# A change to a kernel

A Trainium2 kernel in raw Bass. Each change is traced through the code before it is run; then its result is given, and at the end why.

## The inputs

The reference program's inputs, by name, type and shape:

~~~text
x: float32 [32, 64, 128]
ctx_1024: float32 [32, 1601, 128]
mask_BxS2_ik0: int32 [32, 1601]
mask_1x1xSxS2_bk1: bool [1, 1, 64, 1601]
mask_BxSxS2_bk1: bool [32, 64, 1601]
L0_xattn_Wq: float32 [128, 128]
L0_xattn_bq: float32 [128]
L0_xattn_Wk: float32 [128, 128]
L0_xattn_bk: float32 [128]
L0_xattn_Wv: float32 [128, 128]
L0_xattn_bv: float32 [128]
L0_attn_W_to: float32 [64, 128]
L0_attn_log_decay: float32 [32]
L0_attn_frequencies: float32 [32]
L0_attn_W_from: float32 [128, 64]
L0_attn_ln1_g: float32 [128]
L0_attn_ln1_b: float32 [128]
L0_attn_ln3_g: float32 [128]
L0_attn_ln3_b: float32 [128]
L0_attn_W_ffn1: float32 [512, 128]
L0_attn_b_ffn1: float32 [512]
L0_attn_W_ffn2: float32 [128, 512]
L0_attn_b_ffn2: float32 [128]
L0_ffn_Wg: float32 [128, 16]
L0_ffn_w1: float32 [16, 128, 512]
L0_ffn_w2: float32 [16, 512, 128]
L1_xattn_Wq: float32 [128, 128]
L1_attn_W_attn: float32 [128, 256]
L1_attn_b_attn: float32 [256]
L1_attn_W_k2: float32 [128, 128]
L1_attn_b_k2: float32 [128]
L1_attn_W_proj: float32 [128, 128]
L1_attn_b_proj: float32 [128]
L1_ffn_uzman_embeddings: float32 [8, 128]
L1_ffn_W1: float32 [8, 128, 512]
L1_ffn_b1: float32 [8, 512]
L1_ffn_W2: float32 [8, 512, 128]
L1_ffn_b2: float32 [8, 128]
L1_ffn_onbellek_durumu: float32 [8]
L2_xattn_W_q: float32 [128, 128]
L2_xattn_W_k: float32 [128, 128]
L2_xattn_W_v: float32 [128, 128]
L2_xattn_W_o: float32 [128, 128]
L2_attn_W_in: float32 [512, 128]
L2_attn_conv_w: float32 [256, 1, 4]
L2_attn_conv_b: float32 [256]
L2_attn_W_x: float32 [96, 256]
L2_attn_W_dt: float32 [256, 64]
L2_attn_b_dt: float32 [256]
L2_attn_log_A: float32 [256, 16]
L2_attn_D_param: float32 [256]
L2_attn_W_out: float32 [128, 256]
L2_attn_ln_w: float32 [128]
L2_attn_ln_b: float32 [128]
L2_ffn_W_base: float32 [128, 128]
L2_ffn_b_base: float32 [128]
L2_ffn_Wd1: float32 [8, 128, 32]
L2_ffn_bd1: float32 [8, 32]
L2_ffn_Wd2: float32 [8, 32, 128]
L2_ffn_bd2: float32 [8, 128]
L2_ffn_Wa_down: float32 [8, 128, 64]
L2_ffn_ba_down: float32 [8, 64]
L2_ffn_Wa_up: float32 [8, 64, 128]
L2_ffn_ba_up: float32 [8, 128]
L3_xattn_Wq: float32 [128, 128]
L3_xattn_bq: float32 [128]
L3_xattn_Wk: float32 [128, 128]
L3_xattn_bk: float32 [128]
L3_xattn_Wv: float32 [128, 128]
L3_xattn_bv: float32 [128]
L3_attn_w_qkv: float32 [384, 128]
L3_attn_w_out: float32 [128, 128]
L3_ffn_w_gate: float32 [352, 128]
L3_ffn_w_up: float32 [352, 128]
L3_ffn_w_down: float32 [128, 352]
~~~

## The kernel

This version passes the check below. Parts that the changes do not touch are left out, as marked.

~~~python
from contextlib import ExitStack
import numpy as np
import concourse.bass as bass
from concourse import mybir
F32 = mybir.dt.float32
BF16 = mybir.dt.bfloat16
I32 = mybir.dt.int32
U32 = mybir.dt.uint32
U8 = mybir.dt.uint8
ALU = mybir.AluOpType
ACT = mybir.ActivationFunctionType
AX = mybir.AxisListType
P = 128
B, S, D = 32, 64, 128
TOK = B * S
# ... lines 16 to 23 left out
class Steps:
    def __init__(self, sem, *parts):
        self.sem, self.where, self.order, self.next = sem, {}, [], 0
        base = 0
        for times, names, *copies in parts:
            for i, n in enumerate(names):
                assert n not in self.where, n
                self.where[n] = (base + i + 1, len(names))
            self.order += names * times
            base += times * len(names)
    def at(self, name, t=0):
        first, per = self.where[name]
        return self.sem, t * per + first
    def before(self, name, t, rounds=1):
        first, per = self.where[name]
        assert first - rounds * per >= 1, name
        return self.sem, t * per + (first - rounds * per)
    def did(self, name):
        assert self.order[self.next] == name, (self.order[self.next], name)
        self.next += 1
        return self.sem
class RoundSteps(Steps):
# ... lines 46 to 58 left out
    def did(self, name):
        sem, amount = self.inc(name)
        assert amount == 1, name
        return sem
# ... lines 63 to 81 left out
        self.core, self.nc, self.name, self.ctx = core, core.nc, name, ExitStack()
# ... lines 83 to 90 left out
    def sem(self, name):
        return self.ctx.enter_context(self.nc.semaphore(f"{self.name}_{name}"))
# ... lines 93 to 100 left out
        self.V = [name(n) for n in LN_STEPS_V + ["T2"] * turned]
# ... lines 102 to 108 left out
def ln_vector(c, dve, V, A, PE, tp, n=None):
# ... lines 110 to 123 left out
        at = slice(4 * i, 4 * i + 4)
# ... lines 125 to 145 left out
def ln_scalar(c, act, V, A, PE, tp, n=None):
# ... lines 147 to 180 left out
def ln_tensor(c, pe, V, A, PE, tp, n=None):
# ... lines 182 to 195 left out
        block = s.block()
        @block.sync
        def _(sp):
            sp.dma_start(c.x[:, :, :], a["x"].rearrange("(t p) d -> p t d", p=P)).then_inc(loaded, 16)
            sp.dma_start(c.ident[:, :], a["c_ident"]).then_inc(loaded, 16)
            sp.wait_ge(loaded, 32)
        @block.vector
        def _(dve):
            nc.vector.memset(c.eps[:, :], EPS).then_inc(eps_set, 1)
            dve.wait_ge(eps_set, 1)
# ... lines 206 to 208 left out
        block = s.block()
        @block.sync
        def _(sp):
            sp.dma_start(c.a["out"].rearrange("(t p) d -> p t d", p=P), c.x[:, :, :]).then_inc(stored, 16)
            sp.wait_ge(stored, 16)
# ... lines 214 to 245 left out
        V = RoundSteps(s.sem("vector_steps"), LN_V + [f"q{i}" for i in range(4)] + ["qbk", "xbv"],
                       [f"ctxT1{g}" for g in range(NG)] + ["oT"] + [f"pT{g}" for g in V_PT] + ["x", "rinv", "o"] +
                       ["masked", "nmax"])
# ... lines 249 to 255 left out
        block = s.block()
# ... lines 257 to 296 left out
        def _(pool):
            pool.wait_ge(*A.at("qk3"))
            def body(r, u, third):
                if not kind(r)[2]:
                    return
                if kind(r)[0]:
                    pool.wait_ge(*PE.at("scores", r - 2))
                if not indicated:
                    pool.wait_ge(mask_in[u], 32 * third + 32)
                    if kind(r)[1]:
                        pool.wait_ge(*A.at("shift", r - 1))
                nc.gpsimd.tensor_copy(qk1[:, u, :], qkT[:, bass.ds(P * r, P)]).then_inc(tile_made, 1)
                if not indicated:
                    nc.gpsimd.tensor_scalar(out_[:, :], mask[:, u, :], 0.0, None, ALU.is_equal).then_inc(out_made, 1)
            rounds(pool, body)
# ... lines 312 to 479 left out
def causal_cross_attention(c, name):
    with Stage(c, name) as s:
        nc, a = c.nc, c.a
        G = NT // 4
# ... lines 484 to 496 left out
        V = Steps(s.sem("vector_steps"), (1, LN_V), (G, ["keysT", "q", "masked", "max", "less", "rows", "rinv", "probs",
                                                        "oT", "x"]))
        A = Steps(s.sem("scalar_steps"), (1, LN_A), (G, ["keys", "qk", "exp", "probsT"]))
        PE = Steps(s.sem("tensor_steps"), (1, LN_P), (G, ["keysT", "q", "qk", "scores", "probsT", "oT", "out"]))
# ... lines 501 to 503 left out
        block = s.block()
        @block.sync
        def _(sp):
            sp.dma_start(w[:, :], a[f"{name}_Wq"]).then_inc(loaded, 16)
            sp.dma_start(wT[:, :], a[f"{name}_WqT"]).then_inc(loaded, 16)
            sp.dma_start(mask[:, :], a["c_pair_causal"]).then_inc(loaded, 16)
            for b in (0, 1):
                src = a["ctx"].rearrange("(t b) k d -> b k t d", b=2)[b, 0:S, :, :]
                sp.dma_start(keys_all[S * b:S * b + S, :, :], src).then_inc(loaded, 16)
        @block.tensor
        def _(pe):
# ... lines 515 to 517 left out
            for g in range(0, G):
# ... lines 519 to 544 left out
        def _(dve):
            ln_vector(c, dve, V, A, PE, tp)
            for g in range(0, G):
# ... lines 548 to 570 left out
        def _(act):
            ln_scalar(c, act, V, A, PE, tp)
            act.wait_ge(loaded, 80)
            for g in range(0, G):
                act.wait_ge(*PE.before("oT", g))
                nc.scalar.copy(keys[:, :, :], keys_all[:, bass.ds(4 * g, 4), :]).then_inc(A.did("keys"), 1)
                act.wait_ge(*PE.at("qk", g))
                nc.scalar.copy(qk[:, :], pqk[:, :]).then_inc(A.did("qk"), 1)
                act.wait_ge(*V.at("less", g))
                nc.scalar.activation(sc[:, :, :], sc[:, :, :], ACT.Exp).then_inc(A.did("exp"), 1)
                act.wait_ge(*PE.at("probsT", g))
                nc.scalar.copy(probsT[:, :, :], four(tp[1])).then_inc(A.did("probsT"), 1)
def of(tag, *names):
    return [f"{tag}_{n}" for n in names]
def self_attention(c, name):
    G = NT // 4
# ... lines 587 to 590 left out
    def groups_in(p):
        u = p - 6 * ((p // 6))
        return [(GROUP[u], p // 6 + AHEAD)] if 0 <= p and p // 6 + AHEAD < G else []
# ... lines 594 to 598 left out
    with Stage(c, name) as s:
# ... lines 600 to 605 left out
        qT, kT = (s.sb(n, [P, G, 512]) for n in ("qT", "kT"))
# ... lines 607 to 610 left out
        V = Steps(s.sem("vector_steps"), (1, LN_V))
        A = Steps(s.sem("scalar_steps"), (1, LN_A))
        PE = Steps(s.sem("tensor_steps"), (1, LN_P))
# ... lines 614 to 616 left out
        block = s.block()
        @block.sync
        def _(sp):
            sp.dma_start(w[:, :, :], a[f"{name}_w"].rearrange("n p d -> p n d")).then_inc(loaded, 16)
            sp.dma_start(cos[:, :], a["c_cos"]).then_inc(loaded, 16)
            sp.dma_start(sin[:, :], a["c_sin"]).then_inc(loaded, 16)
            sp.dma_start(h.eight[:, :], a["c_eight_heads"]).then_inc(loaded, 16)
            sp.dma_start(swap[:, :], a["c_swap"]).then_inc(loaded, 16)
            sp.dma_start(wo[:, :], a[f"{name}_wo"]).then_inc(loaded, 16)
        @block.gpsimd
        def _(pool):
            nc.gpsimd.memset(v[:, :, :, DH], 1.0).then_inc(filled, 1)
            nc.gpsimd.memset(v_swapped[:, :, :, DH], 1.0).then_inc(filled, 1)
            pool.wait_ge(loaded, 96)
            def add(kind, g):
                pool.wait_ge(*h.large.read((kind + "0", g)))
                pool.wait_ge(*h.large.read((kind + "1", g)))
                nc.gpsimd.tensor_tensor((kT if kind == "k" else qT)[:, g, :], straight[kind][g % 2][:, :], turned[kind][g % 2][:, :],
                                        ALU.add).then_inc(added[kind], 1)
            def spread(p):
                pool.wait_ge(added["k"], p // 4 + 1)
                rows_spread(c, pool, h, p, kT[:, p // 4, P * (p % 4):P * (p % 4) + P])
            add("k", 0)
            add("q", 0)
            spread(0)
            spread(1)
            add("k", 1)
            add("q", 1)
            for p in range(2, J):
                spread(p)
                if p in (3, 9):
                    add("k", 2 + p // 6)
                if p in (5, 11):
                    add("q", 2 + p // 6)
# ... lines 651 to 770 left out
def two_step_attention(c, name):
    G = NT // 4
# ... lines 773 to 779 left out
    def groups_in(p):
        return [(GROUP[p - 8 * g + 8], g) for g in range(1, G) if 0 <= p - 8 * g + 8 < len(GROUP)]
# ... lines 782 to 788 left out
    with Stage(c, name) as s:
# ... lines 790 to 797 left out
        qT, kT, k2T = (s.sb(n, [P, G, 512]) for n in ("qT", "kT", "k2T"))
# ... lines 799 to 804 left out
        V = Steps(s.sem("vector_steps"), (1, LN_V))
        A = Steps(s.sem("scalar_steps"), (1, LN_A))
        PE = Steps(s.sem("tensor_steps"), (1, LN_P))
        tp = [h.turn[:, 0, :], h.turn[:, 1, :]]
        block = s.block()
        eights = lambda m: m.rearrange("p (h d) -> p h d", d=DH)
        @block.sync
        def _(sp):
            sp.dma_start(causal[:, :], a["c_causal"]).then_inc(loaded, 16)
            sp.dma_start(strict[:, :], a["c_strict"]).then_inc(loaded, 16)
            sp.dma_start(h.eight[:, :], a["c_eight_heads"]).then_inc(loaded, 16)
            sp.dma_start(w[:, :, :], a[f"{name}_w"].rearrange("n p d -> p n d")).then_inc(loaded, 16)
            sp.dma_start(bias[:, :], a[f"{name}_bias"]).then_inc(loaded, 16)
            sp.dma_start(wp[:, :], a[f"{name}_W_proj"]).then_inc(loaded, 16)
            sp.dma_start(bp[:, :], a[f"{name}_b_proj"].broadcast_to([P, D])).then_inc(loaded, 16)
            sp.dma_start(gate[:, :], a["c_gate"]).then_inc(loaded, 16)
            sp.dma_start(swap[:, :], a["c_swap"]).then_inc(loaded, 16)
            sp.dma_start(shift[:, :], a["c_shift"]).then_inc(loaded, 16)
# ... lines 823 to 998 left out
def spectral_layer(c, name):
    F2 = P
    with Stage(c, name) as s:
# ... lines 1002 to 1028 left out
        V = Steps(s.sem("vector_steps"),
# ... lines 1030 to 1032 left out
        A = Steps(s.sem("scalar_steps"), (1, ["omega", "decay", "sine", "half"] + n1.A + n2.A + ["u1", "u3"] + n3.A),
                  (4, [f"g{i}" for i in range(4)]))
        PE = Steps(s.sem("tensor_steps"), (1, n2.P + [f"u{i}" for i in range(4)]), (S, ["step"], 2),
# ... lines 1036 to 1039 left out
        block = s.block()
        @block.sync
        def _(sp):
            sp.dma_start(raw[:, 0:1], a[f"{name}_decay"]).then_inc(loaded, 16)
            sp.dma_start(raw[:, 1:2], a[f"{name}_freq"]).then_inc(loaded, 16)
            sp.dma_start(halves[:, :], a["c_halves"]).then_inc(loaded, 16)
            sp.dma_start(freq[:, :], a["c_freq"]).then_inc(loaded, 16)
            sp.dma_start(cols[:, :], a[f"{name}_cols"]).then_inc(loaded, 16)
            sp.dma_start(wto[:, :], a[f"{name}_W_toT"]).then_inc(loaded, 16)
            sp.dma_start(wfrom[:, :], a[f"{name}_W_fromT"]).then_inc(loaded, 16)
            sp.dma_start(w1[:, :], a[f"{name}_W1T"]).then_inc(loaded, 16)
            sp.dma_start(b1[:, :], a[f"{name}_b1"]).then_inc(loaded, 16)
            sp.dma_start(w2[:, :, :], a[f"{name}_W2T"].rearrange("(c p) d -> p c d", p=P)).then_inc(loaded, 16)
            sp.dma_start(b2[:, :], a[f"{name}_b2"].broadcast_to([P, D])).then_inc(loaded, 16)
        @block.tensor
        def _(pe):
# ... lines 1056 to 1065 left out
            for k in range(0, S // 2):
                for u in (0, 1):
                    t = 2 * k + u
                    pe.wait_ge(*V.before("clip", t))
# ... lines 1070 to 1084 left out
            for i in range(0, 4):
                for k in range(4):
                    pe.wait_ge(*(A.at(f"g{k - 2}", i) if k >= 2 else A.before(f"g{k + 2}", i)))
# ... lines 1088 to 1090 left out
                pe.wait_ge(*V.before("x", i))
# ... lines 1092 to 1149 left out
        def _(act):
            act.wait_ge(loaded, 176)
            nc.scalar.activation(omega[:, :], raw[:, 1:2], ACT.Tanh).then_inc(A.did("omega"), 1)
            nc.scalar.activation(decay[:, :], raw[:, 0:1], ACT.Sigmoid).then_inc(A.did("decay"), 1)
            act.wait_ge(*A.at("omega"))
            nc.scalar.activation(sine[:, :], omega[:, :], ACT.Sin, scale=0.1).then_inc(A.did("sine"), 1)
            nc.scalar.activation(half[:, :], omega[:, :], ACT.Sin, scale=0.05).then_inc(A.did("half"), 1)
            ln_scalar(c, act, V, A, PE, tp, n1)
            ln_scalar(c, act, V, A, PE, tp, n2)
            for i in (1, 3):
                act.wait_ge(*PE.at(f"u{i}"))
                nc.scalar.copy(uT[:, 512 * i:512 * i + 512], big[0:F2, 1, :]).then_inc(A.did(f"u{i}"), 1)
            ln_scalar(c, act, V, A, PE, tp, n3)
            for i in range(0, 4):
                act.wait_ge(*PE.before("out", i))
                for k in range(4):
                    act.wait_ge(*PE.at(f"h{k}", i))
                    nc.scalar.activation(g[:, k, :], tp[k % 2], ACT.Gelu, bias=b1[:, k:k + 1]).then_inc(A.did(f"g{k}"), 1)
def capacity_experts(c, name):
    E, CAP, F = 16, TOK // 16, 512
    FC = F // P
    with Stage(c, name) as s:
# ... lines 1172 to 1202 left out
        V = Steps(s.sem("vector_steps"),
# ... lines 1204 to 1208 left out
        A = Steps(s.sem("scalar_steps"), (1, LN_A + ["exp", "sT1", "sT3"]), (E, ["relu"], 2))
        PE = Steps(s.sem("tensor_steps"), (1, LN_P + ["logits", "counts"] + [f"sT{i}" for i in range(4)]),
# ... lines 1211 to 1215 left out
        block = s.block()
# ... lines 1217 to 1239 left out
        def _(pool):
            pool.wait_ge(*V.at("to"))
            pool.wait_ge(zeroed, 16)
            for t in range(NT):
                nc.gpsimd.indirect_dma_start(dispatched, bass.IndirectOffsetOnAxis(ap=to[:, t:t + 1], axis=0), c.xn[:, t, :], None,
                                             bounds_check=TOK - 1, oob_is_err=False).then_inc(sent, 16)
            pool.wait_ge(*V.at("frm"))
            pool.wait_ge(stored, 16)
            for t in range(NT):
                nc.gpsimd.indirect_dma_start(got[:, t, :], None, results, bass.IndirectOffsetOnAxis(ap=frm[:, t:t + 1], axis=0),
                                             bounds_check=TOK - 1, oob_is_err=False).then_inc(fetched, 16)
        @block.tensor
        def _(pe):
# ... lines 1253 to 1273 left out
            for e2 in range(0, E // 2):
                for u in (0, 1):
# ... lines 1276 to 1281 left out
                    pe.wait_ge(*V.before("out", e, 2))
# ... lines 1283 to 1359 left out
        def _(act):
            ln_scalar(c, act, V, A, PE, tp)
            act.wait_ge(*V.at("less"))
            nc.scalar.activation(ex[:, :, :], ex[:, :, :], ACT.Exp).then_inc(A.did("exp"), 1)
            for i in (1, 3):
                act.wait_ge(*PE.at(f"sT{i}"))
                nc.scalar.copy(slotsT[:, 512 * i:512 * i + 512], tp[1]).then_inc(A.did(f"sT{i}"), 1)
            for e2 in range(0, E // 2):
                for u in (0, 1):
                    e = 2 * e2 + u
                    act.wait_ge(*PE.at("h", e))
                    nc.scalar.activation(hT[:, u, :, :].rearrange("p c k -> p (c k)"), ph[:, u, :], ACT.Relu)\
                        .then_inc(A.did("relu"), 1)
def routed_experts(c, name):
    E, F = 8, 512
    FC = F // P
    with Stage(c, name) as s:
# ... lines 1377 to 1405 left out
        V = Steps(s.sem("vector_steps"), (1, ["ones", "bonus"] + LN_V + ["emb2"] + ROUTE + ["wT0", "wT2"] +
                                          [f"b2_{i}" for i in range(4)]), (E, [f"x{i}" for i in range(4)], 2))
        A = Steps(s.sem("scalar_steps"), (1, LN_A + ["sq", "tn", "te", "exp", "wT1", "wT3"]),
                  (E, ["b1e"] + [f"g{i}{k}" for i in range(4) for k in range(FC)], 2))
        PE = Steps(s.sem("tensor_steps"), (1, LN_P + ["sim", "te"] + [f"wT{i}" for i in range(4)] + [f"b2_{i}" for i in range(4)]),
# ... lines 1411 to 1414 left out
        block = s.block()
        @block.sync
        def _(sp):
            sp.dma_start(emb[:, :], a[f"{name}_embT"]).then_inc(loaded, 16)
            sp.dma_start(te[:, :], a[f"{name}_bonus"].broadcast_to([P, E])).then_inc(loaded, 16)
            sp.dma_start(iota[:, :, :], a["c_eight"]).then_inc(loaded, 16)
            sp.dma_start(b1[:, :, :], a[f"{name}_b1"]).then_inc(loaded, 16)
            sp.dma_start(b2[:, :], a[f"{name}_b2"]).then_inc(loaded, 16)
            def load(e, u):
                sp.dma_start(w1[:, u, :], a[f"{name}_W1"][bass.ds(e, 1), :, :].rearrange("a d f -> (a d) f"))\
                    .then_inc(w_in[u], 16)
                sp.dma_start(w2[:, u, :, :], a[f"{name}_W2"][bass.ds(e, 1), :, :].rearrange("a (c p) d -> p (a c) d", p=P))\
                    .then_inc(w_in[u], 16)
            load(0, 0)
            load(1, 1)
            for e2 in range(1, E // 2):
                for u in (0, 1):
                    sp.wait_ge(*PE.at("out3", 2 * e2 + u - 2))
                    load(2 * e2 + u, u)
        @block.tensor
        def _(pe):
# ... lines 1436 to 1461 left out
            for e2 in range(0, E // 2):
                for u in (0, 1):
                    e = 2 * e2 + u
                    pe.wait_ge(w_in[u], 32 * e2 + 32)
                    for i in range(4):
                        for k in range(FC):
                            if i or u:
                                pe.wait_ge(*A.at(f"g{i - 1}{k}" if i else f"g3{k}", e if i else e - 1))
                            else:
                                pe.wait_ge(*A.before(f"g3{k}", e))
# ... lines 1472 to 1474 left out
                        pe.wait_ge(*(V.at(f"x{i - 2}", e) if i >= 2 else V.before(f"x{i + 2}", e)))
# ... lines 1476 to 1481 left out
        def _(dve):
# ... lines 1483 to 1541 left out
            nc.vector.tensor_tensor(part2[:, :, :], hit2[:, :, :], wt[:, :, 1:2].broadcast_to([P, NT, E]), ALU.mult)\
                .then_inc(V.did("part2"), 1)
            dve.wait_ge(*V.at("part2"))
            nc.vector.tensor_tensor(weights[:, :, :], part1[:, :, :], part2[:, :, :], ALU.add).then_inc(V.did("weights"), 1)
            for i in (0, 2):
                dve.wait_ge(*PE.at(f"wT{i}"))
                nc.vector.tensor_copy(weightsT[:, 512 * i:512 * i + 512], tp[0][0:E, :]).then_inc(V.did(f"wT{i}"), 1)
            for i in range(4):
                dve.wait_ge(*PE.at(f"b2_{i}"))
                xs = c.x[:, 4 * i:4 * i + 4, :].rearrange("p i d -> p (i d)")
                nc.vector.tensor_tensor(xs, po[:, i % 2, :], xs, ALU.add).then_inc(V.did(f"b2_{i}"), 1)
            dve.wait_ge(*V.at("b2_3"))
            for e2 in range(0, E // 2):
                for u in (0, 1):
                    e = 2 * e2 + u
                    for i in range(4):
                        dve.wait_ge(*V.before(f"x{i}", e))
                        dve.wait_ge(*PE.at(f"out{i}", e))
                        for j in range(4):
                            xs = c.x[:, 4 * i + j, :]
                            last = nc.vector.scalar_tensor_tensor(out=xs, in0=po[:, i % 2, P * j:P * j + P],
                                                                  scalar=weights[:, 4 * i + j, bass.ds(e, 1)], in1=xs,
                                                                  op0=ALU.mult, op1=ALU.add)
                        last.then_inc(V.did(f"x{i}"), 1)
        @block.scalar
        def _(act):
            ln_scalar(c, act, V, A, PE, tp)
            act.wait_ge(*V.at("ln_xn3"))
            act.wait_ge(*A.at("ln_xn3"))
            nc.scalar.activation(c.sq[:, :, :], c.xn[:, :, :], ACT.Square).then_inc(A.did("sq"), 1)
            act.wait_ge(*V.at("tn"))
            nc.scalar.activation(tn[:, :], tn[:, :], ACT.Sqrt).then_inc(A.did("tn"), 1)
            act.wait_ge(*V.at("te"))
            nc.scalar.activation(te[:, :], te[:, :], ACT.Sqrt).then_inc(A.did("te"), 1)
            act.wait_ge(*V.at("gap"))
            nc.scalar.activation(ex[:, :], gap[:, :], ACT.Exp).then_inc(A.did("exp"), 1)
            for i in (1, 3):
                act.wait_ge(*PE.at(f"wT{i}"))
                nc.scalar.copy(weightsT[:, 512 * i:512 * i + 512], tp[1][0:E, :]).then_inc(A.did(f"wT{i}"), 1)
            for e2 in range(0, E // 2):
                for u in (0, 1):
                    e = 2 * e2 + u
                    act.wait_ge(*A.before("g33", e))
                    nc.scalar.copy(b1e[:, u, :], b1[:, bass.ds(e, 1), :].rearrange("p a k -> p (a k)")).then_inc(A.did("b1e"), 1)
                    act.wait_ge(*A.at("b1e", e))
                    for i in range(4):
                        for k in range(FC):
                            if k == 0:
                                act.wait_ge(*(PE.at(f"out{i - 2}", e) if i >= 2 else PE.before(f"out{i + 2}", e)))
                            act.wait_ge(*PE.at(f"h{i}{k}", e))
                            nc.scalar.activation(g[:, i % 2, k, :], ph[:, k, :], ACT.Gelu, bias=b1e[:, u, k:k + 1]).then_inc(A.did(f"g{i}{k}"), 1)
def selective_scan_layer(c, name):
    N, R, HALF = 16, 64, 2
    DT_MIN, DT_MAX = 0.001, 0.1
    with Stage(c, name) as s:
        nc, a = c.nc, c.a
        cols = s.sb("cols", [P, 2])
        win = s.sb("win", [P, 4 * D])
        taps, cb = s.sb("taps", [P, HALF, 4]), s.sb("cb", [P, HALF])
        wx, wdt = s.sb("wx", [P, HALF, R + 2 * N]), s.sb("wdt", [R, HALF * P])
        bdt, dp = s.sb("bdt", [P, HALF]), s.sb("dp", [P, HALF])
        la, na = s.sb("la", [P, HALF, N]), s.sb("na", [P, HALF, N])
        wo = s.sb("wo", [P, HALF, D])
        zeros = s.sb("zeros", [P, P])
        hT = s.sb("hT", [P, TOK])
        xi = s.sb("xi", [P, HALF, TOK])
        zs = s.sb("zs", [P, HALF, TOK])
        cv = s.sb("u", [P, HALF, TOK])
        dt = s.sb("dt", [P, HALF, TOK])
        xbc = s.sb("xbc", [R + 2 * N, TOK])
        bb, cc = s.sb("bb", [P, 2, TOK]), s.sb("cc", [P, 2, TOK])
        da, db = s.sb("da", [P, HALF, TOK]), s.sb("db", [P, HALF, TOK])
        hs = [[db[:, 0, :], db[:, 1, :]], [c.sq[:, :, :].rearrange("p t d -> p (t d)"), hT[:, :]]]
        ps = s.ps("all", [P, 8, 512])
        loaded, stored = s.sem("loaded"), s.sem("stored")
        b_in, c_in = [s.sem("b_in0"), s.sem("b_in1")], [s.sem("c_in0"), s.sem("c_in1")]
        n1 = Norm(c, turned=False)
        n2 = Norm(c, "in", c.xn, xi[:, 0, :].rearrange("p (t d) -> p t d", d=D), hT, cols[:, 0:1], cols[:, 1:2], of="ln")
        quads = [(hf, i) for hf in range(HALF) for i in range(4)]
        V = Steps(s.sem("vector_steps"),
# ... lines 1622 to 1632 stand in the diff
        tp = [ps[:, 6 + i, :] for i in (0, 1)]
        seq = lambda m: m.rearrange("p (b q) -> p b q", q=S)
        block = s.block()
        @block.sync
        def _(sp):
            for dst, src in ((cols[:, :], a[f"{name}_cols"]), (win[:, :], a[f"{name}_W_inT"]),
                             (taps[:, :, :], a[f"{name}_conv_w"].rearrange("(h p) k -> p h k", p=P)),
                             (wx[:, :, :], a[f"{name}_W_xT"].rearrange("(h p) n -> p h n", p=P)),
                             (wdt[:, :], a[f"{name}_W_dtT"]), (la[:, :, :], a[f"{name}_log_A"].rearrange("(h p) n -> p h n", p=P)),
                             (wo[:, :, :], a[f"{name}_W_outT"].rearrange("(h p) n -> p h n", p=P)),
                             (cb[:, :], a[f"{name}_vecs"][0]), (bdt[:, :], a[f"{name}_vecs"][1]), (dp[:, :], a[f"{name}_vecs"][2])):
                sp.dma_start(dst, src).then_inc(loaded, 16)
            sp.wait_ge(*V.at("xbc2"))
            sp.wait_ge(*A.at("xbc3"))
            sp.dma_start(a["scratch_rows"], xbc[R:R + 2 * N, :]).then_inc(stored, 16)
            sp.wait_ge(stored, 16)
            def load(n, u):
                sp.dma_start(bb[:, u, :], a["scratch_rows"][bass.ds(n, 1), :].broadcast_to([P, TOK])).then_inc(b_in[u], 16)
                sp.dma_start(cc[:, u, :], a["scratch_rows"][bass.ds(n + N, 1), :].broadcast_to([P, TOK])).then_inc(c_in[u], 16)
            load(0, 0)
# ... lines 1653 to 1659 stand in the diff
            ln_tensor(c, pe, V, A, PE, tp, n2)
            pe.wait_ge(*V.at("in_T2"))
            pe.wait_ge(*A.at("in_T3"))
            pe.wait_ge(loaded, 160)
            order = [(blk, i) for pair in (0, 1) for i in range(4) for blk in (pair, 2 + pair)]
            for n, (blk, i) in enumerate(order):
                if n >= 4:
                    pe.wait_ge(*(V.at(f"xi{(n - 4) // 2}") if blk < 2 else A.at(f"z{(n - 4) // 2}")))
                nc.tensor.matmul(ps[:, (0 if blk < 2 else 2) + i % 2, :], win[:, P * blk:P * blk + P], hT[:, 512 * i:512 * i + 512],
                                 start=True, stop=True).then_inc(PE.did(f"in{n}"), 1)
            pe.wait_ge(*A.at("u1"))
            for i in range(4):
                if i >= 2:
                    pe.wait_ge(*(A if i % 2 else V).at(f"xbc{i - 2}"))
                for hf in range(HALF):
                    last = nc.tensor.matmul(ps[0:R + 2 * N, 4 + i % 2, :], wx[:, hf, :], cv[:, hf, 512 * i:512 * i + 512],
                                            start=(hf == 0), stop=(hf == 1))
                last.then_inc(PE.did(f"xbc{i}"), 1)
            pe.wait_ge(*V.at("xbc2"))
            pe.wait_ge(*A.at("xbc3"))
            for n, (hf, i) in enumerate(quads):
                if n >= 4:
                    pe.wait_ge(*V.at(f"pre{n - 4}"))
                nc.tensor.matmul(ps[:, n % 4, :], wdt[:, P * hf:P * hf + P], xbc[0:R, 512 * i:512 * i + 512],
                                 start=True, stop=True).then_inc(PE.did(f"dt{n}"), 1)
            pe.wait_ge(*V.at("dt"))
            for b in range(8):
                nc.tensor.matmul(ps[:, b, :], zeros[:, :], cv[:, 0, 0:512], start=True, stop=False, skip_group_check=True)
            for n2_ in range(0, N // 2):
# ... lines 1689 to 1695 stand in the diff
                        last.then_inc(PE.did(f"y{hf}"), 1)
            for b in range(8):
                last = nc.tensor.matmul(ps[:, b, :], zeros[:, :], cv[:, 0, 0:512], start=False, stop=True, skip_group_check=True)
            last.then_inc(PE.did("ysum"), 1)
            pe.wait_ge(*V.at("gate1"))
            for i in range(4):
                for j in range(4):
                    t = 4 * i + j
                    for hf in range(HALF):
# ... lines 1705 to 1719 stand in the diff
            dve.wait_ge(*A.at("la"))
            nc.vector.tensor_scalar(na[:, :, :], la[:, :, :], -1.0, None, ALU.mult).then_inc(V.did("na"), 1)
            nc.vector.memset(da[:, :, :], 0.0).then_inc(V.did("da0"), 1)
            ln_vector(c, dve, V, A, PE, tp, n1)
            ln_vector(c, dve, V, A, PE, tp, n2)
            order = [(hf, i) for hf in (0, 1) for i in range(4)]
            for n, (hf, i) in enumerate(order):
                dve.wait_ge(*PE.at(f"in{2 * n}"))
                nc.vector.tensor_copy(xi[:, hf, 512 * i:512 * i + 512], ps[:, i % 2, :]).then_inc(V.did(f"xi{n}"), 1)
            dve.wait_ge(*V.at("xi7"))
            for hf in range(HALF):
                x3, u3 = seq(xi[:, hf, :]), seq(cv[:, hf, :])
                nc.vector.tensor_scalar(cv[:, hf, :], xi[:, hf, :], taps[:, hf, 3:4], cb[:, hf:hf + 1], ALU.mult, ALU.add)\
                    .then_inc(V.did(f"cv{hf}3"), 1)
                for k in (2, 1, 0):
                    m = 3 - k
                    dve.wait_ge(*V.at(f"cv{hf}{k + 1}"))
                    nc.vector.scalar_tensor_tensor(out=u3[:, :, m:S], in0=x3[:, :, 0:S - m], scalar=taps[:, hf, k:k + 1],
                                                   in1=u3[:, :, m:S], op0=ALU.mult, op1=ALU.add).then_inc(V.did(f"cv{hf}{k}"), 1)
            for i in (0, 2):
                dve.wait_ge(*PE.at(f"xbc{i}"))
                nc.vector.tensor_copy(xbc[:, 512 * i:512 * i + 512], ps[0:R + 2 * N, 4, :]).then_inc(V.did(f"xbc{i}"), 1)
            for n, (hf, i) in enumerate(quads):
                dve.wait_ge(*PE.at(f"dt{n}"))
                nc.vector.tensor_scalar(dt[:, hf, 512 * i:512 * i + 512], ps[:, n % 4, :], bdt[:, hf:hf + 1], 0.0, ALU.add, ALU.min)\
                    .then_inc(V.did(f"pre{n}"), 1)
            dve.wait_ge(*A.at("ln"))
            nc.vector.tensor_scalar(dt[:, :, :], dt[:, :, :], DT_MIN, DT_MIN, ALU.add, ALU.max).then_inc(V.did("low"), 1)
            dve.wait_ge(*V.at("low"))
# ... lines 1749 to 1766 stand in the diff
                                               in1=ps[:, 4 * hf:4 * hf + 4, :].rearrange("p i n -> p (i n)"),
                                               op0=ALU.mult, op1=ALU.add).then_inc(V.did(f"skip{hf}"), 1)
                dve.wait_ge(*V.at(f"skip{hf}"))
                nc.vector.tensor_tensor(xi[:, hf, :], db[:, hf, :], zs[:, hf, :], ALU.mult).then_inc(V.did(f"gate{hf}"), 1)
            nc.vector.tensor_tensor(c.x[:, :, :], c.x[:, :, :], c.xn[:, :, :], ALU.add).then_inc(V.did("res"), 1)
            dve.wait_ge(*V.at("res"))
            for i in range(4):
                dve.wait_ge(*PE.at(f"out{i}"))
                xs = c.x[:, 4 * i:4 * i + 4, :].rearrange("p i d -> p (i d)")
                nc.vector.tensor_tensor(xs, ps[:, i, :], xs, ALU.add).then_inc(V.did(f"x{i}"), 1)
        @block.scalar
        def _(act):
            act.wait_ge(loaded, 160)
            nc.scalar.activation(la[:, :, :], la[:, :, :], ACT.Exp).then_inc(A.did("la"), 1)
            ln_scalar(c, act, V, A, PE, tp, n1)
            ln_scalar(c, act, V, A, PE, tp, n2)
            for n, (hf, i) in enumerate(quads):
                act.wait_ge(*PE.at(f"in{2 * n + 1}"))
                nc.scalar.activation(zs[:, hf, 512 * i:512 * i + 512], ps[:, 2 + i % 2, :], ACT.Silu).then_inc(A.did(f"z{n}"), 1)
            for hf in range(HALF):
                act.wait_ge(*V.at(f"cv{hf}0"))
                nc.scalar.activation(cv[:, hf, :], cv[:, hf, :], ACT.Silu).then_inc(A.did(f"u{hf}"), 1)
            for i in (1, 3):
                act.wait_ge(*PE.at(f"xbc{i}"))
                nc.scalar.copy(xbc[:, 512 * i:512 * i + 512], ps[0:R + 2 * N, 5, :]).then_inc(A.did(f"xbc{i}"), 1)
            act.wait_ge(*V.at("pre7"))
            nc.scalar.activation(dt[:, :, :], dt[:, :, :], ACT.Exp).then_inc(A.did("e"), 1)
            act.wait_ge(*A.at("e"))
            nc.scalar.activation(dt[:, :, :], dt[:, :, :], ACT.Ln, bias=1.0).then_inc(A.did("ln"), 1)
            act.wait_ge(*V.at("dt"))
            for n2_ in range(0, N // 2):
                for u in (0, 1):
                    n = 2 * n2_ + u
                    for hf in range(HALF):
                        act.wait_ge(*V.before(f"scan{hf}", n))
                        nc.scalar.activation(seq(da[:, hf, :])[:, :, 1:S], seq(dt[:, hf, :])[:, :, 1:S], ACT.Exp,
                                             scale=na[:, hf, bass.ds(n, 1)]).then_inc(A.did(f"da{hf}"), 1)
def chosen_adapters(c, name):
    E, HID, R = 8, 32, 64
    with Stage(c, name) as s:
        nc, a = c.nc, c.a
        wd1, bd1 = s.sb("wd1", [P, 2 * P]), s.sb("bd1", [P, 2])
        wd2, bd2 = s.sb("wd2", [P, 2, D]), s.sb("bd2", [P, E])
        wad, bad = s.sb("wad", [P, 4 * P]), s.sb("bad", [P, 4])
        wau, bau = s.sb("wau", [P, 4, D]), s.sb("bau", [E, D])
        wb, bb = s.sb("wb", [P, D]), s.sb("bb", [P, D])
        rank, diag = s.sb("rank", [P, E, B]), s.sb("diag", [E, E])
        ones = s.sb("ones", [P, P])
        hid = s.sb("hid", [P, 2, 512])
        diff, sq = s.sb("diff", [P, 2, 512]), s.sb("sq", [P, 2, 512])
        loss = s.sb("loss", [P, E, B])
        full = s.sb("full", [P, E, B])
        least, vote, most = s.sb("least", [P, B]), s.sb("vote", [P, E, B]), s.sb("most", [P, B])
        hot = s.sb("hot", [P, E, B])
        mask = s.sb("mask", [P, 4, B])
        own, hot8 = s.sb("own", [E, E, B]), s.sb("hot8", [E, B])
        xg, hg = s.sb("xg", [P, 512]), s.sb("hg", [E, 512])
        ad, adm = s.sb("ad", [P, 4, 512]), s.sb("adm", [P, 4, 512])
        turn = s.ps("turn", [P, 2, 512])
        ps = s.ps("ps", [P, 6, 512])
        loaded = s.sem("loaded")
        V = Steps(s.sem("vector_steps"), (1, LN_V + ["ones", "bb"]),
                  (4, sum([[f"diff{e}", f"loss{e}"] for e in range(E)], [])),
                  (1, ["full", "least", "vote", "votes", "most", "hot", "mask0", "mask1", "own", "hot8"]),
                  (4, ["hg"] + [f"adm{k}" for k in range(4)] + ["x"]))
        A = Steps(s.sem("scalar_steps"), (1, LN_A), (4, ["hid0", "hid1"] + [f"sq{e}" for e in range(E)]),
                  (4, ["xg"] + [f"ad{k}" for k in range(4)]))
        PE = Steps(s.sem("tensor_steps"), (1, LN_P), (4, ["hid0", "hid1"] + [f"rec{e}" for e in range(E)]),
                   (1, ["full"]), (4, [f"ad{k}" for k in range(4)] + ["out"]))
        tp = [turn[:, i, :] for i in (0, 1)]
        seq = lambda m: m.rearrange("p (b q) -> p b q", q=S)
        block = s.block()
        @block.sync
        def _(sp):
            for dst, src in ((wd1, "wd1"), (bd1, "bd1"), (bd2, "bd2"), (wad, "wad"), (bad, "bad"), (bau, "bau"), (wb, "wb")):
                sp.dma_start(dst[:, :], a[f"{name}_{src}"]).then_inc(loaded, 16)
            sp.dma_start(wd2[:, :, :], a[f"{name}_wd2"].rearrange("(c p) d -> p c d", p=P)).then_inc(loaded, 16)
            sp.dma_start(wau[:, :, :], a[f"{name}_wau"].rearrange("(c p) d -> p c d", p=P)).then_inc(loaded, 16)
            sp.dma_start(bb[:, :], a[f"{name}_bb"].broadcast_to([P, D])).then_inc(loaded, 16)
            sp.dma_start(rank[:, :, :], a["c_rank"]).then_inc(loaded, 16)
            sp.dma_start(diag[:, :], a["c_ident"][0:E, 0:E]).then_inc(loaded, 16)
        @block.tensor
        def _(pe):
# ... lines 1850 to 1853 left out
            for i in range(0, 4):
                pe.wait_ge(*A.before("sq7", i))
# ... lines 1856 to 1858 left out
                for e in range(E):
                    if e % 4 == 0:
                        pe.wait_ge(*A.at(f"hid{e // 4}", i))
                    pe.wait_ge(*(V.at(f"diff{e - 4}", i) if e >= 4 else V.before(f"diff{e + 4}", i)))
# ... lines 1863 to 1869 left out
            for i in range(0, 4):
                for k in range(4):
                    pe.wait_ge(*A.before(f"ad{k}", i))
# ... lines 1873 to 1884 left out
        def _(dve):
# ... lines 1886 to 1894 left out
            for i in range(0, 4):
                for e in range(E):
                    dve.wait_ge(*(A.at(f"sq{e - 2}", i) if e >= 2 else A.before(f"sq{e + 6}", i)))
# ... lines 1898 to 1927 left out
            for i in range(0, 4):
                dve.wait_ge(*V.before("x", i))
# ... lines 1930 to 1940 left out
        def _(act):
            ln_scalar(c, act, V, A, PE, tp)
            act.wait_ge(loaded, 192)
            for i in range(0, 4):
                act.wait_ge(*V.before("loss7", i))
                for k in (0, 1):
                    act.wait_ge(*PE.at(f"hid{k}", i))
                    nc.scalar.activation(hid[:, k, :], ps[:, k, :], ACT.Relu, bias=bd1[:, k:k + 1]).then_inc(A.did(f"hid{k}"), 1)
                for e in range(E):
                    if e >= 2:
                        act.wait_ge(*V.at(f"loss{e - 2}", i))
                    act.wait_ge(*V.at(f"diff{e}", i))
                    nc.scalar.activation(sq[:, e % 2, :], diff[:, e % 2, :], ACT.Square).then_inc(A.did(f"sq{e}"), 1)
            for i in range(0, 4):
                act.wait_ge(*V.before("x", i))
                nc.scalar.copy(xg[:, :], c.xnT[:, bass.ds(512 * i, 512)]).then_inc(A.did("xg"), 1)
                for k in range(4):
                    act.wait_ge(*PE.at(f"ad{k}", i))
                    nc.scalar.activation(ad[:, k, :], ps[:, k, :], ACT.Relu, bias=bad[:, k:k + 1]).then_inc(A.did(f"ad{k}"), 1)
# ... lines 1960 to 2009 left out
    I = 352
# ... lines 2011 to 2028 left out
        V = RoundSteps(s.sem("vector_steps"), of("w", *Q_V) + ["wgT", "wdT"] + Norm(c, turned=False).V + of("x", *Q_V) + ["xT0", "xT2"],
                       of("h", *Q_V) + ["h0", "h1", "hT0", "hT2", "h2", "x", "h3"])
# ... lines 2031 to 2036 left out
        block = s.block()
# ... lines 2038 to 2043 left out
        def _(sp):
            sp.dma_start(w[:, :], a[f"{name}_w"]).then_inc(loaded, 16)
# ... lines 2046 to 2165 left out
def many_head_cross_attention(c, name):
# ... lines 2167 to 2174 left out
    with Stage(c, name) as s:
# ... lines 2176 to 2199 left out
        V = Steps(s.sem("vector_steps"), (1, ["set"] + LN_V + [f"q{i}" for i in range(4)]))
        A = Steps(s.sem("scalar_steps"), (1, LN_A + ["capT"]))
        PE = Steps(s.sem("tensor_steps"), (1, LN_P + [f"q{i}" for i in range(4)] + ["capT"]))
# ... lines 2203 to 2237 left out
        block = s.block()
        @block.sync
        def _(sp):
            for dst, src in ((wq, "wq"), (wk, "wk"), (wv, "wv"), (wo, "wo")):
                sp.dma_start(dst[:, :], a[f"{name}_{src}"]).then_inc(loaded, 16)
            sp.dma_start(own_dims[:, :], a["c_own_dims"]).then_inc(loaded, 16)
            sp.dma_start(delta[:, :], a["c_delta"]).then_inc(loaded, 16)
            sp.dma_start(four[:, :], a["c_heads"]).then_inc(loaded, 16)
            for h in (0, 1):
                sp.dma_start(mask[S * h:S * h + S, :], a["mask_all"]).then_inc(loaded, 16)
            for n in range(B):
                u = n % 2
                if n >= 2:
                    sp.wait_ge(prep_done, prep_at["T", n - 2, 3])
                sp.dma_start(ctx[:, u, 0:KC - 1, :], a["ctx"][n, 0:(KC - 1) * P, :].rearrange("(j p) d -> p j d", p=P))\
                    .then_inc(ctx_in[u], 16)
                sp.dma_start(ctx[0:KREST, u, KC - 1, :], a["ctx"][n, (KC - 1) * P:KEYS, :]).then_inc(ctx_in[u], 16)
        @block.gpsimd
        def _(pool):
            nc.gpsimd.memset(ones_b[:, :], 1.0).then_inc(filled, 1)
            for u in range(3):
                nc.gpsimd.memset(v[u][:, :, :, :], 1.0).then_inc(filled, 1)
            nc.gpsimd.memset(parts[:, :, :, :], 0.0).then_inc(filled, 1)
            pool.wait_ge(loaded, 144)
            def own_queries(n):
                if n >= 3:
                    pool.wait_ge(scored, 2 * ROUND * (n - 2))
                nc.gpsimd.tensor_tensor(qb[n % 3][:, :, :], qT[:, S * n:S * n + S].unsqueeze(1).broadcast_to([P, 4, S]),
                                        four[:, :].unsqueeze(2).broadcast_to([P, 4, S]), ALU.mult).then_inc(qb_made, 1)
            pool.wait_ge(*V.at("q3"))
            for n in range(3):
                own_queries(n)
            for n in range(3, B):
                own_queries(n)
# ... lines 2272 to 2756 left out
~~~

## The check

Each version is built for the chip and then run in the instruction-level simulator with its race detector on. The run must end, and the outputs must be finite and agree with the reference within bounds. A version can fail by a data race, a semaphore race, a deadlock, NaN or inf, wrong values, a read of memory that it has not written, or a refusal by the build. The simulator fills memory that was never written with NaN and refuses most reads of bytes that still belong to an earlier tile.

## Change 1, to the kernel above

~~~diff
--- before.py
+++ after.py
@@ -1622,11 +1622,10 @@
                   (1, ["zeros", "na", "da0"] + n1.V + n2.V + [f"xi{n}" for n in range(8)] +
                    [f"cv{hf}{k}" for hf in range(HALF) for k in (3, 2, 1, 0)] + ["xbc0", "xbc2"] +
                    [f"pre{n}" for n in range(8)] + ["low", "dt", "dtu"]),
-                  (N, ["db0", "scan0", "db1", "scan1"], 2), (1, ["skip0", "gate0", "skip1", "gate1", "res"] + [f"x{i}" for i in range(4)]))
+                  (N, ["db0", "scan0", "hc0", "db1", "scan1", "hc1"], 2), (1, ["skip0", "gate0", "skip1", "gate1", "res"] + [f"x{i}" for i in range(4)]))
         A = Steps(s.sem("scalar_steps"),
                   (1, ["la"] + n1.A + n2.A + [f"z{n}" for n in range(8)] + ["u0", "u1", "xbc1", "xbc3", "e", "ln"]),
                   (N, ["da0", "da1"], 2))
-        G = Steps(s.sem("gpsimd_steps"), (N, ["hc0", "hc1"], 2))
         PE = Steps(s.sem("tensor_steps"),
                    (1, n2.P + [f"in{n}" for n in range(16)] + [f"xbc{i}" for i in range(4)] + [f"dt{n}" for n in range(8)]),
                    (N, ["y0", "y1"], 2), (1, ["ysum"] + [f"out{i}" for i in range(4)]))
@@ -1653,7 +1652,7 @@
             load(1, 1)
             for n2_ in range(1, N // 2):
                 for u in (0, 1):
-                    sp.wait_ge(*G.at("hc1", 2 * n2_ + u - 2))
+                    sp.wait_ge(*V.at("hc1", 2 * n2_ + u - 2))
                     load(2 * n2_ + u, u)
         @block.tensor
         def _(pe):
@@ -1689,7 +1688,7 @@
                 for u in (0, 1):
                     n = 2 * n2_ + u
                     for hf in range(HALF):
-                        pe.wait_ge(*G.at(f"hc{hf}", n))
+                        pe.wait_ge(*V.at(f"hc{hf}", n))
                         for i in range(4):
                             last = nc.tensor.matmul(ps[:, 4 * hf + i, :], c.ident[:, :], hs[u][hf][:, 512 * i:512 * i + 512],
                                                     start=False, stop=False, skip_group_check=True)
@@ -1705,15 +1704,6 @@
                         last = nc.tensor.matmul(ps[:, i, P * j:P * j + P], xi[:, hf, P * t:P * t + P], wo[:, hf, :],
                                                 start=(hf == 0), stop=(hf == 1))
                 last.then_inc(PE.did(f"out{i}"), 1)
-        @block.gpsimd
-        def _(pool):
-            for n2_ in range(0, N // 2):
-                for u in (0, 1):
-                    n = 2 * n2_ + u
-                    pool.wait_ge(c_in[u], 16 * n2_ + 16)
-                    for hf in range(HALF):
-                        pool.wait_ge(*V.at(f"scan{hf}", n))
-                        nc.gpsimd.tensor_tensor(hs[u][hf], hs[u][hf], cc[:, u, :], ALU.mult).then_inc(G.did(f"hc{hf}"), 1)
         @block.vector
         def _(dve):
             nc.vector.memset(zeros[:, :], 0.0).then_inc(V.did("zeros"), 1)
@@ -1749,18 +1739,21 @@
             nc.vector.tensor_scalar(dt[:, :, :], dt[:, :, :], DT_MAX, None, ALU.min).then_inc(V.did("dt"), 1)
             dve.wait_ge(*V.at("dt"))
             nc.vector.tensor_tensor(xi[:, :, :], dt[:, :, :], cv[:, :, :], ALU.mult).then_inc(V.did("dtu"), 1)
+            dve.wait_ge(*V.at("dtu"))
             for n2_ in range(0, N // 2):
                 for u in (0, 1):
                     n = 2 * n2_ + u
                     dve.wait_ge(b_in[u], 16 * n2_ + 16)
+                    dve.wait_ge(c_in[u], 16 * n2_ + 16)
                     for hf in range(HALF):
                         dve.wait_ge(*PE.before(f"y{hf}", n, 2))
-                        dve.wait_ge(*V.before("scan1", n))
                         nc.vector.tensor_tensor(hs[u][hf], xi[:, hf, :], bb[:, u, :], ALU.mult).then_inc(V.did(f"db{hf}"), 1)
                         dve.wait_ge(*V.at(f"db{hf}", n))
                         dve.wait_ge(*A.at(f"da{hf}", n))
                         nc.vector.tensor_tensor_scan(hs[u][hf], da[:, hf, :], hs[u][hf], 0.0, ALU.mult, ALU.add)\
                             .then_inc(V.did(f"scan{hf}"), 1)
+                        dve.wait_ge(*V.at(f"scan{hf}", n))
+                        nc.vector.tensor_tensor(hs[u][hf], hs[u][hf], cc[:, u, :], ALU.mult).then_inc(V.did(f"hc{hf}"), 1)
             for hf in range(HALF):
                 dve.wait_ge(*PE.at("ysum"))
                 nc.vector.scalar_tensor_tensor(out=db[:, hf, :], in0=cv[:, hf, :], scalar=dp[:, hf:hf + 1],
~~~

### Trace

1. The hunks, in order.
- Hunk 1: the round part of `V` grows from four names to six, `db0, scan0, hc0, db1, scan1, hc1`. The semaphore `G` disappears.
- Hunk 2: the sync queue's reload of `bb[:, u]` and `cc[:, u]` waits on `V.at("hc1", ...)`.
- Hunk 3: the tensor queue's wait before the identity matmuls moves to `V.at(f"hc{hf}", n)`.
- Hunk 4: the gpsimd block goes, with its waits on `c_in[u]` and `V.at(scan)`.
- Hunk 5: the vector queue gains one wait on `dtu`, a wait on `c_in[u]`, a wait on `scan` and the in-place multiply by `cc`. It loses `V.before("scan1", n)`.

2. Counts of `V`. Call b the number of steps before the round part; `dtu` is step b, `dt` b-1, `low` b-2, `pre7` b-3, `pre6` b-4. With `per` 6, db0(n)=b+1+6n, scan0=b+2+6n, hc0=b+3+6n, db1=b+4+6n, scan1=b+5+6n, hc1=b+6+6n. The vector queue calls `did` as db0, scan0, hc0, db1, scan1, hc1, which agrees with the list, so the assertion in `did` holds on every trip. After n=15 the count is b+96 and `skip0` is b+97, as `base += times * len(names)` gives. The loop runs 2*(N//2)=16 rounds, equal to N.

3. Does the scalar queue's unchanged wait still name the right step? It is `act.wait_ge(*V.before(f"scan{hf}", n))`.
- n=0: scan0 gives b-4 and scan1 gives b-1. Both are below what `act.wait_ge(*V.at("dt"))` already demanded, and both pass the `>= 1` assertion.
- n=1: b+2 and b+5, which are scan0(0) and scan1(0).
- n=15: b+86 and b+89, which are scan0(14) and scan1(14).

So `da[:, hf]` is overwritten only after the scan that read it. The `da0` memset is step b or earlier and lies behind `dt`. The new `hc` does not read `da`.

4. The removed wait `V.before("scan1", n)`: what did it order? At n=0 it was step b, `dtu`, the write of `xi` that `db0` reads. The Trainium skill's Vector engine page says that the drain does not make a same-engine read after write safe, so this dependency needs a semaphore. The added `dve.wait_ge(*V.at("dtu"))` stands before the loop and supplies it, for every round, since `xi` is not written again until `gate`.

5. For n≥1 the removed wait ordered `db(n)` after scan1(n-1). Which bytes would need it now?
- n=0, u=0: `db0` writes `db[:, 0]`; hc0 finishes on `db[:, 0]`; then `db1` writes `db[:, 1]` and reads `xi[:, 1]` and `bb[:, 0]`. Nothing overlaps with hc0 still in flight.
- n=1, u=1: `db0` writes `c.sq`, while hc1(0) may still be writing `db[:, 1]`. Disjoint.
- n=2, u=0: `db0` writes `db[:, 0]` again. The prior accesses are hc0(0) and the matmuls of y0(0). `PE.before("y0", 2, 2)` is y0(0) exactly, and those matmuls came after `pe.wait_ge(*V.at("hc0", 0))`. Both the write-after-read and the write-after-write are closed.
- n=15, hf=1: `hT` is written after y1(13), which follows hc1(13).

6. Is the first use of the borrowed buffers ordered? At n=1 `c.sq` and `hT` are overwritten. `hT` was last read by the `in` matmuls. The vector queue has waited for `dt7` on `PE`, which is later in that queue's count. `c.sq` is shared by several stages; in this layer's own lines only `hs` uses it. Some of its other users are in left-out lines, but even if the norms of this layer used it, the vector queue is past `A.at("ln")` and `V.at("dtu")`, which lie behind both norms on either engine.

7. Within one half: `db` writes `hs[u][hf]`, `wait V.at(db)`, the scan reads and writes it, `wait V.at(scan)`, then `hc` reads and writes it. Each dependency has its own wait. The value b+2+6n for scan0 can be reached only when all earlier vector increments have occurred, as this queue alone increments `V` and works in strict order. Could a different increment meet it? After scan0 nothing more is issued until the wait passes, so no.

8. Loads. `c_in[u]` rises by 16 per load. n=0 and n=1 need 16 each; n=2 and n=3 need 32; n=14 and n=15 need 128, after eight loads per slot. Could two loads share one semaphore in flight? The second load into slot u follows hc1(n-2), and hc1(n-2) follows the vector queue's waits on both `b_in[u]` and `c_in[u]` for n-2. Hence each full 16 has arrived first, which the DMA page of the skill demands. hc1(n-2) at b+6+6(n-2) also implies that db0, db1 and hc0 of that round have finished reading `bb[:, u]` and `cc[:, u]`. For n=2 the threshold is b+6; for n=15 it is b+84.

9. Tensor queue. y0(0) waits b+3, y1(0) waits b+6, y0(15) waits b+93, y1(15) waits b+96. The last name exists and is reached. The matmuls read the buffer after the multiply by `cc`, the same data as before. The PSUM banks and flags are untouched: the zero matmuls open all eight banks with `start=True` after `V.at("dt")`, and no vector access to `ps` occurs within the rounds.

10. A cycle? Vector db0(n) needs y0(n-2), load n and nothing later. scan0(n) needs da0(n), which needs scan0(n-1). y(n) needs hc(n). Load n needs hc1(n-2). Every edge points to an equal or earlier round, and inside a round the chain is db, scan, hc, y. The first loads (0 and 1) are unconditional after `stored`. No cycle exists.

11. Legality of the new operation. The vector `tensor_tensor` takes two SBUF inputs, `hs[u][hf]` and `cc[:, u, :]`, both [128, 2048] starting at partition 0. They share a quadrant, so the skill's hazard for vector inputs in different quadrants is absent. The output equals one input exactly, element for element, and `tensor_tensor` has no two-port mode, so the split access order of that mode does not apply. Dtype and arithmetic are those of the pool multiply, a plain float product.

12. Leftovers. All lines of this layer are printed or in the diff, and no use of `G` remains. Other stages shown, such as `chosen_adapters`, go from the tensor to the vector block without a gpsimd block.

13. The tail. `skip` waits on `ysum`, which follows y1(15) and thus hc1(15), so `db[:, hf]` is free. `gate` overwrites `xi[:, hf]` after `V.at(skip)`, a count that covers all `db` reads.

14. Weighing. No fault was found. The riskiest new access is the vector write of `hs[u][hf]` at n≥2 without the old wait, closed by `dve.wait_ge(*PE.before(f"y{hf}", n, 2))`. The other exposed point, the read of `xi` at n=0, is closed by the wait on `dtu`. The forecast is that the version passes, with the multiply simply moved to the vector queue.

Verdict before the run: it passes the check (chance of passing: 96 in 100).

### Result

The version passed the check. It also gave the right result on a Trainium2 chip.

## Why change 1 passed

A near version failed with a data race:

~~~text
RaceCondition: Single-core race (core 0)
READ(L2_attn_xi) without proper synchronization with prior op WRITE(L2_attn_xi) which is DVE instruction #5876, but this READ is only synchronized with DVE instructions through #5875.
Prior Instruction I-30602 : DVE TensorTensor wait:S[L2_attn_vector_steps]>=72 out=[dt.float32@L2_attn_xi_set:[[4096, 128], [1, 4096]]] in=[dt.float32@L2_attn_dt_set:[[4096, 128], [1, 4096]], dt.float32@L2_attn_u_set:[[4096, 128], [1, 4096]]] op=AluOpType.mult  update:S[L2_attn_vector_steps]++1
[cut]
~~~

From that version to this one:

~~~diff
--- before.py
+++ after.py
@@ -1740,4 +1740,5 @@
             dve.wait_ge(*V.at("dt"))
             nc.vector.tensor_tensor(xi[:, :, :], dt[:, :, :], cv[:, :, :], ALU.mult).then_inc(V.did("dtu"), 1)
+            dve.wait_ge(*V.at("dtu"))
             for n2_ in range(0, N // 2):
                 for u in (0, 1):
~~~

The weak point is the first read of `xi` in the rounds. `dtu` writes `xi[:, :, :]`, and `db0` of round 0 reads `xi[:, 0, :]` on the same queue.

In the kernel before the change, `dve.wait_ge(*V.before("scan1", n))` covered this. With four names per round, `scan1` of round 0 minus one round is exactly the step of `dtu`. The change removes that wait, and `dve.wait_ge(*V.at("dtu"))` before the loop replaces it.

The near version lacks only that line. Its message names the write of `L2_attn_xi`, DVE instruction #5876, waiting for `vector_steps` >= 72 (the step of `dt`), with inputs `dt` and `u`: that is `dtu`. The read was synchronized only through #5875. That the reader is `db0` of round 0 is likely, since the printed part of the message does not name it.

The rule is in the message and on the skill's Vector engine page: consecutive Vector instructions do not make a read after write safe.

Later rounds lose nothing. `PE.before(f"y{hf}", n, 2)` frees each `hs[u][hf]`, and the waits on `db`, `scan` and `hc` order the chain within a half.

The trace in hindsight. The forecast was right. Step 4 decided it: it computed what the removed wait meant at n=0 and found the added wait on `dtu`, the very line whose absence fails in the near version.

Step 3 is false where it says of b-4 and b-1 "Both are below what" the wait on `dt` demanded: `dt` is step b-1, so `scan1` gives an equal value. The wait is still already met.

Step 12 rested on left-out lines for `chosen_adapters`, where the start of the vector block is not printed. Step 6 partly did so for the users of `c.sq`. The pass settles both doubts for the checker.

To carry over. When a change removes or renumbers a `before` wait in a round loop, compute what it meant in round 0: it may have been the only order between the last step ahead of the loop and the first read inside it, even on one Vector queue.
